# A change to a kernel

A Trainium2 kernel in Tile for eight cores. Each change is traced through the code before it is run; then its result is given, and at the end why.

## The inputs

From the reference program:

~~~python
kernel_name = 'mk_early_fusion_d1_tok_img1024_r4_4a8fe6'
~~~

The reference program's inputs, by name, type and shape, before any split over the cores:

~~~text
x: bfloat16 [16, 3, 96, 96]
txt: bfloat16 [16, 32, 256]
L0_tok_W: bfloat16 [768, 256]
L0_tok_b: bfloat16 [256]
L0_tok_cls_token: bfloat16 [1, 1, 256]
L0_tok_pos_embedding: bfloat16 [1, 37, 256]
L0_tok_gamma: bfloat16 [256]
L0_tok_beta: bfloat16 [256]
L0_attn_Wq: bfloat16 [256, 256]
L0_attn_bq: bfloat16 [256]
L0_attn_Wk: bfloat16 [256, 256]
L0_attn_bk: bfloat16 [256]
L0_attn_Wv: bfloat16 [256, 256]
L0_attn_bv: bfloat16 [256]
L0_attn_Wg: bfloat16 [256, 256]
L0_attn_bg: bfloat16 [256]
L0_attn_Wo: bfloat16 [256, 256]
L0_attn_bo: bfloat16 [256]
L0_attn_gamma: bfloat16 [256]
L0_attn_beta: bfloat16 [256]
L0_ffn_w1s: bfloat16 [256, 1024]
L0_ffn_w2s: bfloat16 [256, 1024]
L0_ffn_w3s: bfloat16 [1024, 256]
L0_ffn_W1: bfloat16 [8, 256, 1024]
L0_ffn_W2: bfloat16 [8, 256, 1024]
L0_ffn_W3: bfloat16 [8, 1024, 256]
L0_ffn_Wg: bfloat16 [256, 8]
~~~

## The kernel

This version passes the check below.

~~~python
import numpy as np
import ml_dtypes
from concourse import mybir, bass
from concourse import replica_groups as rg
from concourse.libnrt import PhysicalAddress, get_dma_mask_from_physical
BF = mybir.dt.bfloat16
F32 = mybir.dt.float32
U32 = mybir.dt.uint32
I32 = mybir.dt.int32
AF = mybir.ActivationFunctionType
OP = mybir.AluOpType
AX = mybir.AxisListType
ET = mybir.EngineType
ALL3 = ("core_a", "core_b", "hbm")
S = 69
NP = 36
NI = 37
E = 256
EPS = 1e-5
CAP = 128
CH, NCH = 92, 3
H = 64
I_ID, I_L, I_MASK, I_MEAN, I_ONE, I_PAR, I_TRI = 0, 128, 192, 261, 389, 527, 529
I_R0, I_TAB = 657, 785
I_END = 793
def input_shard_spec():
    return {"x": (ALL3, None, None, None), "txt": (ALL3, None, None)}
def _consts():
    c = np.zeros((128, I_END), np.float32)
    c[:, I_ID:I_ID + 128] = np.eye(128)
    L = np.zeros((39, 64), np.float32)
    for m in range(NP):
        L[m + 1, m] = 1.0
        L[NI, m] = 1.0
    L[0, NP] = 1.0
    L[NI + 1, NP] = 1.0
    c[:39, I_L:I_L + 64] = L
    pos = np.array([r + 1 for r in range(NP)] + [0] + list(range(NI, S)))
    t = pos[:, None]
    s = pos[None, :]
    c[:S, I_MASK:I_MASK + S] = np.where(s >= t, 0.99 ** np.maximum(s - t, 0).astype(np.float64), 0.0) * 0.25
    c[:, I_MEAN:I_MEAN + 128] = 1.0 / 256
    c[:, I_ONE:I_ONE + 138] = 1.0
    p = np.arange(128)
    c[:, I_PAR] = ((p // 16) % 2 == 0)
    c[:, I_PAR + 1] = ((p // 16) % 2 == 1)
    c[:, I_TRI:I_TRI + 128] = np.triu(np.ones((128, 128)))
    c[0, I_R0:I_R0 + 128] = 1.0
    c[0, I_TAB:I_TAB + 8] = np.arange(8) * CAP
    return c.astype(ml_dtypes.bfloat16)
def _tab():
    t = np.zeros((8, 128, 8 + NCH), np.float32)
    for r in range(8):
        for e in range(8):
            t[r, 0, e] = (e % 2) * CAP if e // 2 == r % 4 else -1.0e6
        for c in range(NCH):
            t[r, :, 8 + c] = CH * c + np.arange(128) < S * (r % 4)
    return t.astype(ml_dtypes.bfloat16)
def _phys(arm, r):
    return rg.logical_to_physical_core_id(arm.logical - arm.logical % 8 + r, arm.node_id_4)
def _target(arm, r):
    phys = _phys(arm, r)
    return PhysicalAddress.from_phys(phys, node_id=arm.node_id_4), get_dma_mask_from_physical(int(arm) % 128, int(phys) % 128)
def _incoming(arm, r):
    return bin(get_dma_mask_from_physical(int(_phys(arm, r)) % 128, int(arm) % 128)).count("1")
def kernel(tc, ins, outs):
    nc = tc.nc
    V, A, G, T, SY = nc.vector, nc.scalar, nc.gpsimd, nc.tensor, nc.sync
    out = outs[0]
    cst_d = nc.inline_tensor(_consts(), name="cst_d")
    tab_d = nc.inline_tensor(_tab(), name="tab_d")
    x = ins["x"]
    B2 = range(2)
    with tc.sbuf_pool(name="w", bufs=1) as wp, tc.sbuf_pool(name="sb", bufs=2) as sb, \
            tc.psum_pool(name="ps", bufs=1) as ps, tc.manual_schedule():
        def W(name, shape, dt=BF):
            return wp.tile(shape, dt, name=name)
        def PS(name, shape, tag, bufs, dt=F32):
            return ps.tile(shape, dt, name=name, tag=tag, bufs=bufs)
        def row1(name):
            return ins[name][:].rearrange("(o e) -> o e", o=1)
        A.preload_act_table_set("natural_log_exp_and_others")
        zt = W("zt", [128, 512])
        xt = W("xt", [112, 2, 576])
        wt = W("wt", [112, 8, E])
        brow = W("brow", [128, 5, E])
        epst = W("epst", [128, 1], F32)
        V.memset(xt[32:64].rearrange("p b w -> p (b w)").bitcast(F32), 0.0)
        V.memset(zt[:].bitcast(F32), 0.0)
        V.memset(wt[32:64].rearrange("p q e -> p (q e)").bitcast(F32), 0.0)
        V.memset(epst[:], EPS)
        V.memset(brow[:].rearrange("p a e -> p (a e)").bitcast(F32), 0.0)
        wv_ = ins["L0_tok_W"][:, :].rearrange("(c q) e -> c q e", q=16)
        def xload(c, b, eng):
            eng.dma_start(out=xt[16 * c:16 * c + 16, b].rearrange("p (h w) -> p h w", h=6),
                          in_=x[b, c].rearrange("(h p) w -> p h w", p=16))
        G.dma_start(out=wt[64:112], in_=wv_[:, 8:16])
        for c in range(3):
            for b in B2:
                xload(c, b, (SY, A)[b])
        SY.dma_start(out=wt[0:48], in_=wv_[:, 0:8])
        cst = W("cst", [128, I_END])
        R = W("R", [39, E])
        G.dma_start(out=R[0:NI], in_=ins["L0_tok_pos_embedding"][0])
        G.dma_start(out=cst[:], in_=cst_d[:, :])
        G.dma_start(out=R[NI:NI + 1], in_=row1("L0_tok_b"))
        G.dma_start(out=R[NI + 1:NI + 2], in_=ins["L0_tok_cls_token"][0])
        h = [W("h%d" % b, [S, E]) for b in B2]
        tgam = W("tgam", [101, E])
        tbet = W("tbet", [101, E])
        wr = W("wr", [128, 2, 8])
        vrow = W("vrow", [1, 2, E])
        SY.dma_start(out=tgam[:], in_=row1("L0_tok_gamma").to_broadcast([101, E]))
        SY.dma_start(out=tbet[:], in_=row1("L0_tok_beta").to_broadcast([101, E]))
        def wload(name, eng):
            t_ = W(name, [128, 2, E])
            eng.dma_start(out=t_[:], in_=ins[name][:, :].rearrange("(k p) e -> p k e", p=128))
            return t_
        wo = wload("L0_attn_Wo", SY)
        SY.dma_start(out=wr[:], in_=ins["L0_ffn_Wg"][:, :].rearrange("(k p) e -> p k e", p=128))
        wq = wload("L0_attn_Wq", SY)
        wk = wload("L0_attn_Wk", SY)
        for b in B2:
            G.dma_start(out=h[b][NI:S], in_=ins["txt"][b])
        G.dma_start(out=vrow[:, 0], in_=row1("L0_attn_gamma"))
        G.dma_start(out=vrow[:, 1], in_=row1("L0_attn_beta"))
        G.dma_start(out=brow[0:1, 4], in_=row1("L0_attn_bo"))
        for i, nm in enumerate(["bq", "bk", "bv", "bg"]):
            G.dma_start(out=brow[0:1, i], in_=row1("L0_attn_" + nm))
        wv = wload("L0_attn_Wv", SY)
        wg = wload("L0_attn_Wg", SY)
        WN = ["L0_ffn_W1", "L0_ffn_W2", "L0_ffn_W3"]
        def ffn_tiles(tag):
            return W("w1" + tag, [128, 2, 1024]), W("w2" + tag, [128, 2, 1024]), W("w3" + tag, [128, 8, E])
        def ffn_load(tiles, srcs):
            for t_, a in zip(tiles, srcs):
                SY.dma_start(out=t_[:], in_=a.rearrange("(k p) i -> p k i", p=128))
        ws = ffn_tiles("s")
        we = [ffn_tiles(str(i)) for i in range(2)]
        ffn_load(ws[0:2], [ins["L0_ffn_w%ds" % i][:, :] for i in (1, 2)])
        pid = SY.partition_id()
        mine = [[ins[n][bass.ds((pid % 4) * 2 + i, 1)].rearrange("o a b -> (o a) b") for n in WN] for i in range(2)]
        ffn_load(we[0][0:2], mine[0][0:2])
        tab = W("tab", [128, 8 + NCH])
        SY.dma_start(out=tab[:], in_=tab_d[bass.ds(pid, 1)].rearrange("o p e -> (o p) e"))
        ffn_load(we[1][0:2], mine[1][0:2])
        ffn_load([we[0][2]], [mine[0][2]])
        ident = cst[:, I_ID:I_ID + 128]
        ones = cst[:, I_ONE:I_ONE + 138]
        def warm(n, cols=512, tag="L"):
            if n:
                d = PS("dum", [128, 512], tag, 1)
                for _ in range(n):
                    T.matmul(d[:, 0:cols], zt[:, 0:128], zt[:, 0:cols], start=True, stop=True)
        def bn_(src, n, nm):
            st_ = sb.tile([n, 6], F32, name="st" + nm)
            V.bn_stats(st_[:], src)
            return st_
        def aggr(st_, n, nm):
            mv_ = sb.tile([n, 2], F32, name="mv" + nm)
            V.bn_aggr(mv_[:], st_[:])
            return mv_
        def rstd(mv_, n, nm):
            rs_ = sb.tile([n, 1], F32, name="rs" + nm)
            A.activation(rs_[:], mv_[:, 1:2], AF.Ln, bias=epst[0:n])
            A.activation(rs_[:], rs_[:], AF.Exp, scale=-0.5)
            return rs_
        mhalf = W("mhalf", [S, 1], F32)
        V.memset(mhalf[:], -0.5)
        def rstd2(mv_, nm):
            ve_ = sb.tile([S, 1], F32, name="ve" + nm)
            rs_ = sb.tile([S, 1], F32, name="rs" + nm)
            V.tensor_scalar(ve_[:], mv_[:, 1:2], EPS, None, OP.add)
            G.tensor_tensor(rs_[:], ve_[:], mhalf[:], OP.pow)
            return rs_
        def tpose(src, nm):
            pt = PS("pt" + nm, [128, 2, S + 1], "A", 2, BF)
            for k in range(2):
                T.transpose(pt[:, k, 0:S], src[:, 128 * k:128 * k + 128], ident[0:S, 0:S])
            return pt[:, :, 0:S]
        warm(9)
        V.tensor_copy(xt[64:112, 0, 0:568], xt[0:48, 0, 8:576])
        V.tensor_copy(xt[64:112, 1, 0:568], xt[0:48, 1, 8:576])
        pe_ = PS("pe", [101, E], "A", 2)
        T.matmul(pe_[0:64], cst[0:39, I_L:I_L + 64], R[:], start=True, stop=False)
        T.matmul(pe_[64:64 + NI], cst[0:39, I_L:I_L + NI], R[:], start=True, stop=False)
        for i in range(8):
            for b in B2:
                T.matmul(pe_[64 * b:64 * b + NP], xt[:, b].rearrange("p (n q) -> p n q", q=16)[:, :, i], wt[:, i], start=False, stop=(i == 7))
        pw = PS("pw", [128, 4, 128], "A", 2, BF)
        for kj in range(2):
            for ki in range(2):
                T.transpose(pw[:, 2 * kj + ki], wo[:, ki, 128 * kj:128 * kj + 128], ident)
        pm = PS("pm", [128, 24], "P", 1)
        for k in range(2):
            T.matmul(pm[:, 0:8], cst[:, I_MEAN:I_MEAN + 128], wr[:, k], start=(k == 0), stop=(k == 1))
        warm(3)
        warm(3, 256)
        woT = W("woT", [128, 2, E])
        wrf = W("wrf", [128, 2, 8], F32)
        wrp = W("wrp", [128, 2, 2, 8])
        parf = W("parf", [128, 2], F32)
        st0 = bn_(pe_[:], 101, "0")
        V.tensor_copy(parf[:], cst[:, I_PAR:I_PAR + 2])
        mv0 = aggr(st0, 101, "0")
        rs0 = rstd(mv0, 101, "0")
        A.copy(woT[:].rearrange("p a b -> p (a b)"), pw[:].rearrange("p a b -> p (a b)"))
        t0 = sb.tile([101, E], BF, name="t0")
        V.tensor_tensor(wrf[:], wr[:], pm[:, 0:8].unsqueeze(1).to_broadcast([128, 2, 8]), OP.subtract)
        V.scalar_tensor_tensor(t0[:], pe_[:], mv0[:, 0:1], tgam[:], OP.subtract, OP.mult)
        V.tensor_copy(wrp[:, 0], wrf[:])
        for b in B2:
            r = slice(64 * b, 64 * b + NI)
            V.scalar_tensor_tensor(h[b][0:NI], t0[r], rs0[r], tbet[r], OP.mult, OP.add)
        st10 = bn_(h[0][:], S, "1")
        V.tensor_tensor(wrp[:, 1], wrf[:], wrp[:, 0], OP.subtract)
        mv1 = [aggr(st10, S, "1")]
        st11 = bn_(h[1][:], S, "1")
        hT = [W("hT%d" % b, [128, 2, S]) for b in B2]
        pt = tpose(h[0], "h0")
        A.copy(hT[0][:], pt)
        rs1 = [rstd(mv1[0], S, "1")]
        warm(1)
        pt = tpose(h[1], "h1")
        warm(1)
        for ki in range(2):
            o = pm[:, 8 + 8 * ki:16 + 8 * ki]
            n = 0
            for kj in range(2):
                for z in range(2):
                    T.matmul(o, woT[:, kj, 128 * ki:128 * ki + 128], wrp[:, z, kj], start=(n == 0), stop=(n == 3))
                    n += 1
        pb = PS("pb", [128, 3, 2, 2], "sc", 2, BF)
        for vi in range(3):
            for k in range(2):
                src = brow[0:1, 4] if vi == 2 else vrow[:, vi]
                T.transpose(pb[:, vi, k, 0:1], src[:, 128 * k:128 * k + 128], ident[0:1, 0:1])
        warm(4, 256)
        mv1.append(aggr(st11, S, "1"))
        rs1.append(rstd(mv1[1], S, "1"))
        scr = W("scr", [S, 1])
        A.activation(scr[:], rs1[1][:], AF.Gelu)
        A.copy(hT[1][:], pt)
        xn = [sb.tile([S, E], BF, name="xn") for b in B2]
        xnT = [W("xnT%d" % b, [128, 2, S]) for b in B2]
        def norm1(b):
            V.tensor_scalar(xn[b][:], h[b][:], mv1[b][:, 0:1], rs1[b][:], OP.subtract, OP.mult)
            p_ = tpose(xn[b], "x%d" % b)
            warm(3, 256)
            return p_
        col = W("col", [128, 2, 2], F32)
        wwf = W("wwf", [128, 2, 2, 8], F32)
        wow = W("wow", [128, 2, 2, 2, 8])
        wog = W("wog", [128, 2, 2, E])
        boc = W("boc", [128, 2])
        pt = norm1(0)
        V.tensor_scalar(col[:], pb[:, 0:2, :, 0], 0.5, None, OP.mult)
        V.tensor_copy(boc[:], pb[:, 2, :, 0])
        V.tensor_copy(xnT[0][:], pt)
        V.tensor_scalar(xn[1][:], h[1][:], mv1[1][:, 0:1], rs1[1][:], OP.subtract, OP.mult)
        XP = W("XP", [CH, 2 * NCH, E])
        OHP = W("OHP", [CH, 2 * NCH, 8])
        Y = [W("Y%d" % i, [128, 4, E]) for i in range(2)]
        every = [W("every%d" % b, [S, 8, E]) for b in B2]
        iotaA = W("iotaA", [128, 2, 2, H])
        iotaB = W("iotaB", [S, 2, 8, H], F32)
        for p in range(2):
            G.iota(iotaA[:, p], pattern=[[CAP, 2], [1, H]], base=1 + H * p, channel_multiplier=0, allow_small_or_imprecise_dtypes=True)
        for b in B2:
            G.memset(every[b][:].rearrange("p r e -> p (r e)").bitcast(F32), 0.0)
        for p in range(2):
            G.iota(iotaB[:, p], pattern=[[CAP, 8], [1, H]], base=1 + H * p, channel_multiplier=0, allow_small_or_imprecise_dtypes=True)
        iota8 = W("iota8", [S, 8], U32)
        G.iota(iota8[:], pattern=[[1, 8]], base=0, channel_multiplier=0)
        POOL = [ET.Pool]
        coll = tc.collective(replica_groups=[list(range(8))],
                             shared_outs=[XP[:], OHP[:], Y[0][:], Y[1][:], every[0][:], every[1][:]], sems=8)
        cc = coll.__enter__()
        s_oh, s_x, s_y, s_f = cc.sems[0:2], cc.sems[2:4], cc.sems[4:6], cc.sems[6:8]
        def group(arm):
            return [arm.logical % 8 // 4 * 4 + m for m in range(4)]
        def mask_of(arm, src, ranks):
            mask_ = 0xffff
            for r in ranks:
                mask_ &= get_dma_mask_from_physical(int(_phys(arm, src)) % 128, int(_phys(arm, r)) % 128)
            return mask_
        def send(arm, ranks, sem, moves):
            pas = [_target(arm, r)[0] for r in ranks]
            pieces_ = [([src], [bass.Dst(dst, rid=pa.rid, pnc=pa.pnc, write_sem=sem.sem) for pa in pas]) for dst, src in moves]
            cc.remote_dma_fused([bass.RemoteDMATransfer(dma_engine_mask=mask_of(arm, arm.logical % 8, ranks), pieces=pieces_)])
        def arrivals(arm, senders, ranks):
            return sum(bin(mask_of(arm, r, ranks)).count("1") for r in senders)
        def send_quad(*moves):
            for arm in tc.SwitchCoreId(POOL, n=128):
                gr, me = group(arm), arm.logical % 4
                for sem, buf, src, b in moves:
                    if b is None:
                        pieces_ = [(buf[:, me], src)]
                    else:
                        pieces_, o = [], S * me
                        while o < S * (me + 1):
                            n = min(S * (me + 1), CH * (o // CH + 1)) - o
                            pieces_.append((buf[o % CH:o % CH + n, NCH * b + o // CH], src[o - S * me:o - S * me + n]))
                            o += n
                    send(arm, gr, sem, pieces_)
                for sem, buf, src, b in moves:
                    cc.wait_inc(sem, arrivals(arm, gr, gr), acquire=[buf[:] if b is None else buf[:, NCH * b:NCH * b + NCH]])
        qe = [W("qe%d" % b, [128, 2, 2, S]) for b in B2]
        kt = [W("kt%d" % b, [128, 2, S]) for b in B2]
        def qk(b):
            r = []
            for wi, w, tag in ((1, wk, "sc"), (0, wq, "B")):
                pq = PS("pq", [128, 2, S], tag, 2)
                r.append(pq)
                for m in range(2):
                    T.matmul(pq[:, m], brow[:, wi, 128 * m:128 * m + 128], ones[:, 0:S], start=True, stop=False)
                    for k in range(2):
                        T.matmul(pq[:, m], w[:, k, 128 * m:128 * m + 128], xnT[b][:, k], start=False, stop=(k == 1))
            return r
        def qsplit(b, pq):
            V.tensor_tensor(qe[b][:], pq[:].unsqueeze(1).to_broadcast([128, 2, 2, S]),
                            parf[:].unsqueeze(2).unsqueeze(3).to_broadcast([128, 2, 2, S]), OP.mult)
        pk0, pq0 = qk(0)
        pt1 = tpose(xn[1], "x1")
        A.copy(kt[0][:], pk0[:])
        pmo = pm[:, 8:24].rearrange("p (k e) -> p k e", k=2)
        for vi in range(2):
            V.tensor_tensor(wwf[:, vi], pmo, col[:, vi].unsqueeze(2).to_broadcast([128, 2, 8]), OP.mult)
        V.tensor_copy(wow[:, :, 0], wwf[:])
        V.tensor_copy(xnT[1][:], pt1)
        qsplit(0, pq0)
        pk1, pq1 = qk(1)
        A.copy(kt[1][:], pk1[:])
        mask = cst[0:S, I_MASK:I_MASK + S]
        mk = mask.unsqueeze(1).to_broadcast([S, 4, S])
        sm = [[sb.tile([S, 4, S], BF, name="sm", bufs=8) for j in range(4)] for b in B2]
        def scores(b, j, tag):
            psc = PS("psc", [S, 2, 2, S], tag, 2)
            r = slice(32 * j, 32 * j + 32)
            for m in range(2):
                T.matmul(psc[:, m], kt[b][r, m], qe[b][r, :, m], start=True, stop=True)
            return psc[:].rearrange("p m q s -> p (m q) s")
        def decay(b, j, pv_):
            V.tensor_tensor(sm[b][j][:], pv_, mk, OP.mult)
        def decay2(b, j, pv_):
            sc_ = sb.tile([S, 4, S], BF, name="scb")
            A.copy(sc_[:], pv_)
            return lambda: V.tensor_tensor(sm[b][j][:], sc_[:], mk, OP.mult)
        vt = [W("vt%d" % b, [S, E]) for b in B2]
        ge = [sb.tile([S, E], F32, name="ge") for b in B2]
        sig = [W("sig%d" % b, [S, E]) for b in B2]
        def proj1(o, b, w, bi):
            T.matmul(o, ones[:, 0:S], brow[:, bi], start=True, stop=False)
            for k in range(2):
                T.matmul(o, xnT[b][:, k], w[:, k], start=False, stop=(k == 1))
        def av(b, js):
            for j in js:
                for m in range(2):
                    for q in range(2):
                        hd = m * 8 + j * 2 + q
                        T.matmul(pr[b][:, 16 * hd:16 * hd + 16], sm[b][j][:, 2 * m + q], vt[b][:, 16 * hd:16 * hd + 16], start=True, stop=True)
        def gate1(b, pg):
            A.activation(ge[b][:], pg, AF.Tanh, scale=0.5)
            A.activation(sig[b][:], ge[b][:], AF.Identity, bias=1.0)
        for vi in (1, 0):
            for k in range(2):
                G.tensor_scalar(wog[:, vi, k], wo[:, k], col[:, vi, k:k + 1], None, OP.mult)
        p0 = scores(0, 0, "sc")
        p3 = scores(0, 3, "A")
        p1 = scores(0, 1, "sc")
        p2 = scores(0, 2, "A")
        def proj_to(b, w, bi):
            o = PS("pv", [S, E], "B", 2)
            proj1(o[:], b, w, bi)
            return o
        pv0 = proj_to(0, wv, 2)
        pg0 = proj_to(0, wg, 3)
        decay(0, 0, p0)
        d3 = decay2(0, 3, p3)
        qsplit(1, pq1)
        d2 = decay2(0, 2, p2)
        A.copy(vt[0][:], pv0[:])
        decay(0, 1, p1)
        d3()
        p0 = scores(1, 0, "sc")
        p3 = scores(1, 3, "A")
        p1 = scores(1, 1, "sc")
        p2 = scores(1, 2, "A")
        gate1(0, pg0[:])
        pv1 = proj_to(1, wv, 2)
        d2()
        V.tensor_tensor(wow[:, :, 1], wwf[:], wow[:, :, 0], OP.subtract)
        decay(1, 0, p0)
        d3 = decay2(1, 3, p3)
        d2 = decay2(1, 2, p2)
        A.copy(vt[1][:], pv1[:])
        pr = [PS("pr%d" % b, [S, E], "PL"[b], 1) for b in B2]
        av(0, (0, 1, 3, 2))
        pg1 = proj_to(1, wg, 3)
        gate1(1, pg1[:])
        decay(1, 1, p1)
        d3()
        st20 = bn_(pr[0][:], S, "2")
        d2()
        mv20 = aggr(st20, S, "2")
        rs20 = rstd2(mv20, "2")
        u = [sb.tile([S, E], BF, name="u") for b in B2]
        y = [sb.tile([S, E], BF, name="y") for b in B2]
        sigT = [W("sigT%d" % b, [128, 2, S]) for b in B2]
        yT = [W("yT%d" % b, [128, 2, S]) for b in B2]
        plg, po = [None] * 2, [None] * 2
        def proj(b):
            po[b] = PS("po", [S, E], "B", 2)
            T.matmul(po[b][:], ones[:, 0:S], brow[:, 4], start=True, stop=False)
            T.matmul(po[b][:], ident[0:S, 0:S], h[b][:], start=False, stop=False)
            for k in range(2):
                T.matmul(po[b][:], sigT[b][:, k], wog[:, 1, k], start=False, stop=False)
        def proj_y(b):
            for k in range(2):
                T.matmul(po[b][:], yT[b][:, k], wog[:, 0, k], start=False, stop=(k == 1))
        def logits(b):
            plg[b] = PS("plg", [S, 8], "sc", 2)
            for z in range(2):
                for k in range(2):
                    T.matmul(plg[b][:], boc[:, k:k + 1].to_broadcast([128, S]), wrp[:, z, k], start=(z + k == 0), stop=False)
                    T.matmul(plg[b][:], hT[b][:, k], wrp[:, z, k], start=False, stop=False)
                    T.matmul(plg[b][:], sigT[b][:, k], wow[:, 1, z, k], start=False, stop=False)
        def logits_y(b):
            for z in range(2):
                for k in range(2):
                    T.matmul(plg[b][:], yT[b][:, k], wow[:, 0, z, k], start=False, stop=(z + k == 2))
        x2 = [W("x2%d" % b, [S, E]) for b in B2]
        h2 = [W("h2%d" % b, [S, E], F32) for b in B2]
        oh = W("oh", [S, 2, 8])
        x2T = W("x2T", [128, 2, 2, S])
        mx = [sb.tile([S, 8], F32, name="mx") for b in B2]
        mi = [sb.tile([S, 8], U32, name="mi") for b in B2]
        def onehot(b):
            V.tensor_tensor(oh[:, b], iota8[:], mi[b][:, 0:1].to_broadcast([S, 8]), OP.is_equal)
        def gated(b, mv_):
            V.scalar_tensor_tensor(u[b][:], pr[b][:], mv_[:, 0:1], sig[b][:], OP.subtract, OP.mult)
        hts = W("hts", [128, 8, 2, S])
        w1s, w2s, w3s = ws
        def up(w, its, rhs, n, tag):
            pp = PS("pup", [128, len(its), n], tag[0], tag[1])
            for j, it in enumerate(its):
                for k in range(2):
                    T.matmul(pp[:, j], w[:, k, 128 * it:128 * it + 128], rhs[k], start=(k == 0), stop=(k == 1))
            return pp
        def shared_up(b, g, t1, t2):
            its = range(4 * g, 4 * g + 4)
            rhs = [x2T[:, k, b] for k in range(2)]
            return up(w1s, its, rhs, S, t1), up(w2s, its, rhs, S, t2)
        def gelu(pp, dt=BF):
            m, n = pp[0].shape[1:]
            gl = sb.tile([128, m, n], BF, name="gl%d" % (m * n), bufs=3)
            A.activation(gl[:], pp[0][:], AF.Gelu)
            return gl
        def glu(dst, pp, gl, i0=0, i1=None):
            V.tensor_tensor(dst, pp[1][:, i0:i1], gl[:, i0:i1], OP.mult)
        tri, r0 = cst[:, I_TRI:I_TRI + 128], cst[:, I_R0:I_R0 + 128]
        cn = W("cn", [CH, 8])
        q = W("q", [CH, 2, NCH, 8], F32)
        val = W("val", [CH, 2, NCH], F32)
        Sg = W("Sg", [CH, 3 * NCH, 2 * H])
        def pos_mm(b, tag):
            pp = PS("pos", [128, 2, NCH, 8], tag[0], tag[1])
            o = OHP[:, NCH * b:NCH * b + NCH]
            mm = [(pp[:], tri[0:CH], o.unsqueeze(1).to_broadcast([CH, 2, NCH, 8]))]
            mm += [(pp[:, :, d:NCH], ones[0:CH, 0:128], o[:, 0:NCH - d].unsqueeze(1).to_broadcast([CH, 2, NCH - d, 8])) for d in range(1, NCH)]
            if b:
                mm += [(pp[:], r0[0:CH], cn[:].unsqueeze(1).unsqueeze(1).to_broadcast([CH, 2, NCH, 8]))]
            mm += [(pp[:, 1], r0, tab[:, 0:8].unsqueeze(1).to_broadcast([128, NCH, 8]))]
            for i, (o_, l_, r_) in enumerate(mm):
                T.matmul(o_, l_, r_, start=(i == 0), stop=(i == len(mm) - 1))
            return pp
        def val_of(b, pp):
            o = OHP[:, NCH * b:NCH * b + NCH]
            V.scalar_tensor_tensor(q[:, b], pp[0:CH, 0], CAP + 0.5, o, OP.is_le, OP.mult)
            V.tensor_tensor(q[:, b], pp[0:CH, 1], q[:, b], OP.mult)
            V.tensor_reduce(val[:, b], q[:, b], AX.X, OP.add)
        def pick(eng, p, b):
            for c in range(NCH):
                eng.tensor_scalar(Sg[:, NCH * (p + b) + c], iotaA[0:CH, p].rearrange("p i s -> p (i s)"), val[:, b, c:c + 1], None, OP.is_equal)
        xsT = [W("xsT%d" % p, [128, 2, 2, H]) for p in range(2)]
        def gather(p):
            xs = PS("xs", [128, 2, 2, H], "A", 2)
            n = NCH * (1 + p)
            for k in range(2):
                for c in range(n):
                    T.matmul(xs[:, k].rearrange("p i s -> p (i s)"), XP[:, c, 128 * k:128 * k + 128], Sg[:, NCH * p + c], start=(c == 0), stop=(c == n - 1))
            A.copy(xsT[p][:].rearrange("p k i s -> p (k i s)"), xs[:].rearrange("p k i s -> p (k i s)"))
        ht = [[W("ht%d%d" % (p, i), [128, 8, H]) for i in range(2)] for p in range(2)]
        ys = [W("ys%d" % p, [128, E]) for p in range(2)]
        def expert_up(p, i, its=range(8)):
            rhs = [xsT[p][:, k, i] for k in range(2)]
            return up(we[i][0], its, rhs, H, ("sc", 2)), up(we[i][1], its, rhs, H, ("B", 2))
        def expert_down(p, py):
            for it in range(8):
                for i in range(2):
                    T.matmul(py[H * i:H * i + H], ht[p][i][:, it], we[i][2][:, it], start=(it == 0), stop=(it == 7))
        def own_pos(pp):
            T.matmul(pp[:], tri[0:S, 0:S], oh[:], start=True, stop=False)
            T.matmul(pp[:, 1], r0[0:CH, 0:S], cn[:], start=False, stop=False)
            for c in range(NCH):
                T.matmul(pp[:], tab[0:CH, 8 + c:9 + c].to_broadcast([CH, S]), OHP[:].rearrange("p (b c) e -> p b c e", b=2)[:, :, c], start=False, stop=(c == NCH - 1))
        own = W("own", [S, 2], F32)
        qo = W("qo", [S, 2, 8], F32)
        to = W("to", [S, 2, 8], F32)
        mxf = W("mxf", [128, 1], F32)
        mxi = W("mxi", [128, 1], I32)
        bas = W("bas", [S, 8], F32)
        G.iota(bas[:], pattern=[[CAP, 8]], base=0, channel_multiplier=0, allow_small_or_imprecise_dtypes=True)
        def own_codes(pp):
            V.scalar_tensor_tensor(qo[:], pp[:], CAP + 0.5, oh[:], OP.is_le, OP.mult)
            V.tensor_tensor(to[:], pp[:], bas[:].unsqueeze(1).to_broadcast([S, 2, 8]), OP.add)
            V.tensor_tensor(to[:], to[:], qo[:], OP.mult)
            V.tensor_reduce(own[:], to[:], AX.X, OP.add)
        ST = [W("ST%d" % i, [128, 4, S]) for i in range(3)]
        So = [W("So%d" % i, [S, 8 * H]) for i in range(3)]
        def own_sel(i, eng):
            b, p = ((0, 0), (0, 1), (1, 1))[i]
            eng.tensor_scalar(So[i][:], iotaB[:, p].rearrange("p e s -> p (e s)"), own[:, b:b + 1], None, OP.is_equal)
        def own_T(i, tag):
            pt_ = PS("pST", [128, 4, S + 1], tag[0], tag[1], BF)
            for m in range(4):
                T.transpose(pt_[:, m, 0:S], So[i][:, 128 * m:128 * m + 128], ident[0:S, 0:S])
            return pt_
        A2_, B2_, SC, P1, L1 = ("A", 2), ("B", 2), ("sc", 2), ("P", 1), ("L", 1)
        d3 = [sb.tile([S, E], BF, name="d3") for b in B2]
        def center3(b, mv_):
            V.tensor_scalar(d3[b][:], po[b][:], mv_[:, 0:1], None, OP.subtract)
        def scale3(b, rs_):
            V.tensor_scalar(x2[b][:], d3[b][:], rs_[:], None, OP.mult)
        gated(0, mv20)
        av(1, (0, 1, 3, 2))
        pt = tpose(sig[0], "s0")
        A.copy(sigT[0][:], pt)
        st21 = bn_(pr[1][:], S, "2")
        V.tensor_scalar(y[0][:], u[0][:], rs20[:], None, OP.mult)
        mv21 = aggr(st21, S, "2")
        rs21 = rstd2(mv21, "2")
        gated(1, mv21)
        proj(0)
        pt = tpose(sig[1], "s1")
        A.copy(sigT[1][:], pt)
        pt = tpose(y[0], "y0")
        A.copy(yT[0][:], pt)
        logits(0)
        proj(1)
        proj_y(0)
        logits_y(0)
        V.tensor_scalar(y[1][:], u[1][:], rs21[:], None, OP.mult)
        st30 = bn_(po[0][:], S, "3")
        pt = tpose(y[1], "y1")
        A.copy(yT[1][:], pt)
        logits(1)
        V.max(mx[0][:], plg[0][:])
        mv30 = aggr(st30, S, "3")
        V.max_index(mi[0][:], mx[0][:], plg[0][:])
        rs30 = rstd2(mv30, "3")
        onehot(0)
        send_quad((s_oh[0], OHP, oh[:, 0], 0))
        center3(0, mv30)
        proj_y(1)
        logits_y(1)
        st31 = bn_(po[1][:], S, "3")
        scale3(0, rs30)
        send_quad((s_x[0], XP, x2[0], 0))
        V.max(mx[1][:], plg[1][:])
        mv31 = aggr(st31, S, "3")
        V.max_index(mi[1][:], mx[1][:], plg[1][:])
        rs31 = rstd2(mv31, "3")
        onehot(1)
        center3(1, mv31)
        send_quad((s_oh[1], OHP, oh[:, 1], 1))
        warm(2, 512, "P")
        ptx = tpose(x2[0], "z0")
        A.copy(x2T[:, :, 0], ptx)
        A.copy(h2[0][:], po[0][:])
        warm(1, 512, "P")
        u00 = shared_up(0, 0, P1, L1)
        scale3(1, rs31)
        send_quad((s_x[1], XP, x2[1], 1))
        V.tensor_copy(we[1][2][0:1, 0, 0:1], x2[1][0:1, 0:1])
        ffn_load([we[1][2], w3s], [mine[1][2], ins["L0_ffn_w3s"][:, :]])
        ptx = tpose(x2[1], "z1")
        g00 = gelu(u00)
        A.copy(x2T[:, :, 1], ptx)
        A.copy(h2[1][:], po[1][:])
        pos0 = pos_mm(0, A2_)
        val_of(0, pos0)
        pick(V, 0, 0)
        V.tensor_scalar(cn[:], pos0[0:CH, 0, NCH - 1], float(H), None, OP.max)
        pick(G, 1, 0)
        u01 = shared_up(0, 1, SC, B2_)
        g01 = gelu(u01)
        u11 = shared_up(1, 1, SC, B2_)
        gather(0)
        g11 = gelu(u11)
        glu(hts[:, 4:8, 0], u01, g01)
        pos1 = pos_mm(1, A2_)
        glu(hts[:, 4:8, 1], u11, g11)
        val_of(1, pos1)
        e0 = expert_up(0, 0)
        pick(V, 1, 1)
        V.tensor_reduce(mxf[:], pos1[:, 0, NCH - 1], AX.X, OP.max)
        glu(hts[:, 0:4, 0], u00, g00)
        ge0 = gelu(e0)
        e1 = expert_up(0, 1)
        glu(ht[0][0][:], e0, ge0)
        V.tensor_copy(mxi[:], mxf[:])
        ge1 = gelu(e1)
        gather(1)
        u10 = shared_up(1, 0, P1, L1)
        po_ = PS("posown", [S, 2, 8], "A", 2)
        own_pos(po_)
        glu(ht[0][1][:], e1, ge1)
        own_codes(po_)
        own_sel(0, G)
        own_sel(1, G)
        g10 = gelu(u10)
        glu(hts[:, 0:4, 1], u10, g10)
        e0 = expert_up(1, 0)
        py0 = PS("py", [128, E], "A", 2)
        expert_down(0, py0)
        ge0 = gelu(e0)
        A.copy(ys[0][:], py0[:])
        send_quad((s_y[0], Y[0], ys[0][:], None))
        glu(ht[1][0][:], e0, ge0)
        own_sel(2, V)
        for g in range(2):
            e1 = expert_up(1, 1, range(4 * g, 4 * g + 4))
            ge1 = gelu(e1)
            glu(ht[1][1][:, 4 * g:4 * g + 4], e1, ge1)
        py1 = [PS("py", [128, 128], "A", 2) for k in range(2)]
        for g in range(2):
            for k in range(2):
                for it in range(4 * g, 4 * g + 4):
                    for i in range(2):
                        T.matmul(py1[k][H * i:H * i + H], ht[1][i][:, it], we[i][2][:, it, 128 * k:128 * k + 128], start=(it == 0), stop=(it == 7))
        A.copy(ys[1][:, 0:128], py1[0][:])
        V.tensor_copy(ys[1][:, 128:256], py1[1][:])
        send_quad((s_y[1], Y[1], ys[1][:], None))
        for i in range(2):
            pt = own_T(i, (P1, L1)[i])
            A.copy(ST[i][:], pt[:, :, 0:S])
        pt = own_T(2, SC)
        A.copy(ST[2][:], pt[:, :, 0:S])
        pys = PS("pys", [128, 2, 2, S], "B", 2)
        syT = W("syT", [128, 2, 2, S])
        for k in range(2):
            for it in range(8):
                T.matmul(pys[:, k], w3s[:, it, 128 * k:128 * k + 128], hts[:, it], start=(it == 0), stop=(it == 7))
        A.copy(syT[:], pys[:])
        acc = [PS("acc%d" % b, [S, E], "sc", 2) for b in B2]
        for m in range(4):
            T.matmul(acc[0][:], ST[0][:, m], Y[0][:, m], start=(m == 0), stop=False)
        for b in B2:
            for k in range(2):
                T.matmul(acc[b][:, 128 * k:128 * k + 128], syT[:, k, b], ident, start=(b == 1 and k == 0), stop=False)
        for b in B2:
            for m in range(4):
                T.matmul(acc[b][:], ST[1 + b][:, m], Y[1][:, m], start=False, stop=(m == 3))
        fin = [W("fin%d" % b, [S, E]) for b in B2]
        for b in B2:
            V.tensor_tensor(fin[b][:], acc[b][:], h2[b][:], OP.add)
        mxv = nc.values_load(mxi[96:97, 0:1], engines=[ET.PE, ET.Activation, ET.Pool, ET.SP], min_val=0, max_val=8 * S)
        with tc.If(mxv > CAP):
            ov = W("ov", [S, 2, 8], F32)
            wf = ffn_tiles("f")
            for b in B2:
                G.tensor_scalar(ov[:, b, 0:1], own[:, b:b + 1], 0.5, None, OP.is_lt)
                G.tensor_scalar(ov[:, b], oh[:, b], ov[:, b, 0:1], None, OP.mult)
            for e in range(8):
                ffn_load(wf, [ins[n][e] for n in WN])
                w1, w2, w3 = wf
                for b in B2:
                    hf = sb.tile([128, 8, S], BF, name="hf")
                    for g in range(2):
                        p1 = PS("p1", [128, 4, S], "sc", 2)
                        p2 = PS("p2", [128, 4, S], "B", 2)
                        for pp, w in ((p1, w1), (p2, w2)):
                            for j in range(4):
                                it = 4 * g + j
                                for k in range(2):
                                    T.matmul(pp[:, j], w[:, k, 128 * it:128 * it + 128], x2T[:, k, b], start=(k == 0), stop=(k == 1))
                        gl = sb.tile([128, 4, S], BF, name="glf")
                        gu = sb.tile([128, 4, S], BF, name="glu")
                        A.activation(gl[:], p1[:], AF.Gelu)
                        A.copy(gu[:], p2[:])
                        G.tensor_tensor(hf[:, 4 * g:4 * g + 4], gu[:], gl[:], OP.mult)
                    py = PS("pyf", [S, E], "L", 1)
                    for it in range(8):
                        T.matmul(py[:], hf[:, it], w3[:, it], start=(it == 0), stop=(it == 7))
                    yf = sb.tile([S, E], BF, name="yf")
                    A.mul(yf[:], py[:], ov[:, b, e:e + 1])
                    G.tensor_tensor(fin[b][:], yf[:], fin[b][:], OP.add)
        for arm in tc.SwitchCoreId(POOL, n=128):
            me = arm.logical % 8
            for b in B2:
                send(arm, [0], s_f[b], [(every[b][d:d + r1 - r0, me], fin[b][r0:r1]) for r0, r1, d in ((0, NP, 1), (NP, NI, 0), (NI, S, NI))])
            if me == 0:
                for b in B2:
                    cc.wait_inc(s_f[b], arrivals(arm, range(8), [0]), acquire=[every[b][:]])
        coll.__exit__(None, None, None)
        ov_ = out[:, :, :].rearrange("(r b) s e -> b s r e", b=2)
        for b in B2:
            SY.dma_start(out=ov_[b], in_=every[b][:])
~~~

## The check

Each version is built for the chip and then run in the instruction-level simulator with its race detector on. The run must end, and the outputs must be finite and agree with the reference within bounds. A version can fail by a data race, a semaphore race, a deadlock, NaN or inf, wrong values, a read of memory that it has not written, or a refusal by the build. The simulator fills memory that was never written with NaN and refuses most reads of bytes that still belong to an earlier tile. Tile gives a tile its slot at its first write; tiles of one tag take their slots in the order in which the code first writes them, while other ready work may be reordered; a deadlock over slots is found when the kernel is built.

## Change 1, to the kernel above

~~~diff
--- before.py
+++ after.py
@@ -80,16 +80,22 @@
         def row1(name):
             return ins[name][:].rearrange("(o e) -> o e", o=1)
         A.preload_act_table_set("natural_log_exp_and_others")
-        zt = W("zt", [128, 512])
+        zt = W("zt", [128, 256])
         xt = W("xt", [112, 2, 576])
         wt = W("wt", [112, 8, E])
         brow = W("brow", [128, 5, E])
         epst = W("epst", [128, 1], F32)
+        mhalf = W("mhalf", [S, 1], F32)
+        V.memset(wt[32:64].rearrange("p q e -> p (q e)").bitcast(F32), 0.0)
+        V.memset(zt[:].bitcast(F32), 0.0)
         V.memset(xt[32:64].rearrange("p b w -> p (b w)").bitcast(F32), 0.0)
-        V.memset(zt[:].bitcast(F32), 0.0)
-        V.memset(wt[32:64].rearrange("p q e -> p (q e)").bitcast(F32), 0.0)
         V.memset(epst[:], EPS)
+        V.memset(mhalf[:], -0.5)
         V.memset(brow[:].rearrange("p a e -> p (a e)").bitcast(F32), 0.0)
+        every = [W("every%d" % b, [S, 8, E]) for b in B2]
+        def wipe(b):
+            V.memset(every[b][:].rearrange("p r e -> p (r e)").bitcast(F32), 0.0)
+        wipe(0)
         wv_ = ins["L0_tok_W"][:, :].rearrange("(c q) e -> c q e", q=16)
         def xload(c, b, eng):
             eng.dma_start(out=xt[16 * c:16 * c + 16, b].rearrange("p (h w) -> p h w", h=6),
@@ -98,13 +104,13 @@
         for c in range(3):
             for b in B2:
                 xload(c, b, (SY, A)[b])
-        SY.dma_start(out=wt[0:48], in_=wv_[:, 0:8])
+        G.dma_start(out=wt[0:48], in_=wv_[:, 0:8])
         cst = W("cst", [128, I_END])
         R = W("R", [39, E])
+        G.dma_start(out=cst[:], in_=cst_d[:, :])
         G.dma_start(out=R[0:NI], in_=ins["L0_tok_pos_embedding"][0])
-        G.dma_start(out=cst[:], in_=cst_d[:, :])
-        G.dma_start(out=R[NI:NI + 1], in_=row1("L0_tok_b"))
-        G.dma_start(out=R[NI + 1:NI + 2], in_=ins["L0_tok_cls_token"][0])
+        SY.dma_start(out=R[NI:NI + 1], in_=row1("L0_tok_b"))
+        SY.dma_start(out=R[NI + 1:NI + 2], in_=ins["L0_tok_cls_token"][0])
         h = [W("h%d" % b, [S, E]) for b in B2]
         tgam = W("tgam", [101, E])
         tbet = W("tbet", [101, E])
@@ -144,12 +150,12 @@
         tab = W("tab", [128, 8 + NCH])
         SY.dma_start(out=tab[:], in_=tab_d[bass.ds(pid, 1)].rearrange("o p e -> (o p) e"))
         ffn_load(we[1][0:2], mine[1][0:2])
-        ffn_load([we[0][2]], [mine[0][2]])
         ident = cst[:, I_ID:I_ID + 128]
         ones = cst[:, I_ONE:I_ONE + 138]
         def warm(n, cols=512, tag="L"):
+            n, cols = n * (1 + cols // 512), min(cols, 256)
             if n:
-                d = PS("dum", [128, 512], tag, 1)
+                d = PS("dum", [128, 256], tag, 1)
                 for _ in range(n):
                     T.matmul(d[:, 0:cols], zt[:, 0:128], zt[:, 0:cols], start=True, stop=True)
         def bn_(src, n, nm):
@@ -165,8 +171,6 @@
             A.activation(rs_[:], mv_[:, 1:2], AF.Ln, bias=epst[0:n])
             A.activation(rs_[:], rs_[:], AF.Exp, scale=-0.5)
             return rs_
-        mhalf = W("mhalf", [S, 1], F32)
-        V.memset(mhalf[:], -0.5)
         def rstd2(mv_, nm):
             ve_ = sb.tile([S, 1], F32, name="ve" + nm)
             rs_ = sb.tile([S, 1], F32, name="rs" + nm)
@@ -181,12 +185,15 @@
         warm(9)
         V.tensor_copy(xt[64:112, 0, 0:568], xt[0:48, 0, 8:576])
         V.tensor_copy(xt[64:112, 1, 0:568], xt[0:48, 1, 8:576])
+        wipe(1)
         pe_ = PS("pe", [101, E], "A", 2)
-        T.matmul(pe_[0:64], cst[0:39, I_L:I_L + 64], R[:], start=True, stop=False)
-        T.matmul(pe_[64:64 + NI], cst[0:39, I_L:I_L + NI], R[:], start=True, stop=False)
+        T.matmul(pe_[0:64], zt[:, 0:64], zt[:], start=True, stop=False)
+        T.matmul(pe_[64:64 + NI], zt[:, 0:NI], zt[:], start=True, stop=False)
         for i in range(8):
             for b in B2:
-                T.matmul(pe_[64 * b:64 * b + NP], xt[:, b].rearrange("p (n q) -> p n q", q=16)[:, :, i], wt[:, i], start=False, stop=(i == 7))
+                T.matmul(pe_[64 * b:64 * b + NP], xt[:, b].rearrange("p (n q) -> p n q", q=16)[:, :, i], wt[:, i], start=False, stop=False)
+        T.matmul(pe_[0:64], cst[0:39, I_L:I_L + 64], R[:], start=False, stop=True)
+        T.matmul(pe_[64:64 + NI], cst[0:39, I_L:I_L + NI], R[:], start=False, stop=True)
         pw = PS("pw", [128, 4, 128], "A", 2, BF)
         for kj in range(2):
             for ki in range(2):
@@ -209,19 +216,34 @@
         V.tensor_tensor(wrf[:], wr[:], pm[:, 0:8].unsqueeze(1).to_broadcast([128, 2, 8]), OP.subtract)
         V.scalar_tensor_tensor(t0[:], pe_[:], mv0[:, 0:1], tgam[:], OP.subtract, OP.mult)
         V.tensor_copy(wrp[:, 0], wrf[:])
-        for b in B2:
+        pb = PS("pb", [128, 3, 2, 2], "sc", 2, BF)
+        for vi in range(3):
+            for k in range(2):
+                src = brow[0:1, 4] if vi == 2 else vrow[:, vi]
+                T.transpose(pb[:, vi, k, 0:1], src[:, 128 * k:128 * k + 128], ident[0:1, 0:1])
+        col = W("col", [128, 2, 2], F32)
+        for vi in range(2):
+            V.tensor_scalar(col[:, vi], pb[:, vi, :, 0], (-0.5, 0.5)[vi], None, OP.mult)
+        wog = W("wog", [128, 2, 2, E])
+        def wog_(vi):
+            for k in range(2):
+                G.tensor_scalar(wog[:, vi, k], wo[:, k], col[:, vi, k:k + 1], None, OP.mult)
+        wog_(1)
+        def h_of(b):
             r = slice(64 * b, 64 * b + NI)
             V.scalar_tensor_tensor(h[b][0:NI], t0[r], rs0[r], tbet[r], OP.mult, OP.add)
+        h_of(0)
         st10 = bn_(h[0][:], S, "1")
         V.tensor_tensor(wrp[:, 1], wrf[:], wrp[:, 0], OP.subtract)
         mv1 = [aggr(st10, S, "1")]
+        rs1 = [rstd(mv1[0], S, "1")]
+        h_of(1)
         st11 = bn_(h[1][:], S, "1")
         hT = [W("hT%d" % b, [128, 2, S]) for b in B2]
-        pt = tpose(h[0], "h0")
-        A.copy(hT[0][:], pt)
-        rs1 = [rstd(mv1[0], S, "1")]
+        pth = [None] * 2
+        pth[0] = tpose(h[0], "h0")
         warm(1)
-        pt = tpose(h[1], "h1")
+        pth[1] = tpose(h[1], "h1")
         warm(1)
         for ki in range(2):
             o = pm[:, 8 + 8 * ki:16 + 8 * ki]
@@ -230,46 +252,38 @@
                 for z in range(2):
                     T.matmul(o, woT[:, kj, 128 * ki:128 * ki + 128], wrp[:, z, kj], start=(n == 0), stop=(n == 3))
                     n += 1
-        pb = PS("pb", [128, 3, 2, 2], "sc", 2, BF)
-        for vi in range(3):
-            for k in range(2):
-                src = brow[0:1, 4] if vi == 2 else vrow[:, vi]
-                T.transpose(pb[:, vi, k, 0:1], src[:, 128 * k:128 * k + 128], ident[0:1, 0:1])
-        warm(4, 256)
-        mv1.append(aggr(st11, S, "1"))
-        rs1.append(rstd(mv1[1], S, "1"))
+        warm(2, 256)
         scr = W("scr", [S, 1])
-        A.activation(scr[:], rs1[1][:], AF.Gelu)
-        A.copy(hT[1][:], pt)
+        A.activation(scr[:], rs1[0][:], AF.Gelu)
+        for b in B2:
+            A.copy(hT[b][:], pth[b])
         xn = [sb.tile([S, E], BF, name="xn") for b in B2]
         xnT = [W("xnT%d" % b, [128, 2, S]) for b in B2]
+        wwf = W("wwf", [128, 2, 2, 8], F32)
+        wow = W("wow", [128, 2, 2, 2, 8])
+        boc = W("boc", [128, 2])
         def norm1(b):
             V.tensor_scalar(xn[b][:], h[b][:], mv1[b][:, 0:1], rs1[b][:], OP.subtract, OP.mult)
-            p_ = tpose(xn[b], "x%d" % b)
-            warm(3, 256)
-            return p_
-        col = W("col", [128, 2, 2], F32)
-        wwf = W("wwf", [128, 2, 2, 8], F32)
-        wow = W("wow", [128, 2, 2, 2, 8])
-        wog = W("wog", [128, 2, 2, E])
-        boc = W("boc", [128, 2])
-        pt = norm1(0)
-        V.tensor_scalar(col[:], pb[:, 0:2, :, 0], 0.5, None, OP.mult)
+        norm1(0)
+        mv1.append(aggr(st11, S, "1"))
         V.tensor_copy(boc[:], pb[:, 2, :, 0])
-        V.tensor_copy(xnT[0][:], pt)
-        V.tensor_scalar(xn[1][:], h[1][:], mv1[1][:, 0:1], rs1[1][:], OP.subtract, OP.mult)
+        rs1.append(rstd2(mv1[1], "1"))
+        wog_(0)
+        pt0 = tpose(xn[0], "x0")
+        warm(2, 256)
+        V.tensor_copy(xnT[0][:], pt0)
+        pmo = pm[:, 8:24].rearrange("p (k e) -> p k e", k=2)
+        for vi in range(2):
+            V.tensor_tensor(wwf[:, vi], pmo, col[:, vi].unsqueeze(2).to_broadcast([128, 2, 8]), OP.mult)
+        V.tensor_copy(wow[:, :, 0], wwf[:])
+        norm1(1)
         XP = W("XP", [CH, 2 * NCH, E])
         OHP = W("OHP", [CH, 2 * NCH, 8])
         Y = [W("Y%d" % i, [128, 4, E]) for i in range(2)]
-        every = [W("every%d" % b, [S, 8, E]) for b in B2]
         iotaA = W("iotaA", [128, 2, 2, H])
         iotaB = W("iotaB", [S, 2, 8, H], F32)
         for p in range(2):
             G.iota(iotaA[:, p], pattern=[[CAP, 2], [1, H]], base=1 + H * p, channel_multiplier=0, allow_small_or_imprecise_dtypes=True)
-        for b in B2:
-            G.memset(every[b][:].rearrange("p r e -> p (r e)").bitcast(F32), 0.0)
-        for p in range(2):
-            G.iota(iotaB[:, p], pattern=[[CAP, 8], [1, H]], base=1 + H * p, channel_multiplier=0, allow_small_or_imprecise_dtypes=True)
         iota8 = W("iota8", [S, 8], U32)
         G.iota(iota8[:], pattern=[[1, 8]], base=0, channel_multiplier=0)
         POOL = [ET.Pool]
@@ -307,10 +321,10 @@
                     cc.wait_inc(sem, arrivals(arm, gr, gr), acquire=[buf[:] if b is None else buf[:, NCH * b:NCH * b + NCH]])
         qe = [W("qe%d" % b, [128, 2, 2, S]) for b in B2]
         kt = [W("kt%d" % b, [128, 2, S]) for b in B2]
-        def qk(b):
+        def qk(b, tk):
             r = []
-            for wi, w, tag in ((1, wk, "sc"), (0, wq, "B")):
-                pq = PS("pq", [128, 2, S], tag, 2)
+            for wi, w, tag, n in ((1, wk) + tk, (0, wq, "B", 2)):
+                pq = PS("pq", [128, 2, S], tag, n)
                 r.append(pq)
                 for m in range(2):
                     T.matmul(pq[:, m], brow[:, wi, 128 * m:128 * m + 128], ones[:, 0:S], start=True, stop=False)
@@ -320,17 +334,6 @@
         def qsplit(b, pq):
             V.tensor_tensor(qe[b][:], pq[:].unsqueeze(1).to_broadcast([128, 2, 2, S]),
                             parf[:].unsqueeze(2).unsqueeze(3).to_broadcast([128, 2, 2, S]), OP.mult)
-        pk0, pq0 = qk(0)
-        pt1 = tpose(xn[1], "x1")
-        A.copy(kt[0][:], pk0[:])
-        pmo = pm[:, 8:24].rearrange("p (k e) -> p k e", k=2)
-        for vi in range(2):
-            V.tensor_tensor(wwf[:, vi], pmo, col[:, vi].unsqueeze(2).to_broadcast([128, 2, 8]), OP.mult)
-        V.tensor_copy(wow[:, :, 0], wwf[:])
-        V.tensor_copy(xnT[1][:], pt1)
-        qsplit(0, pq0)
-        pk1, pq1 = qk(1)
-        A.copy(kt[1][:], pk1[:])
         mask = cst[0:S, I_MASK:I_MASK + S]
         mk = mask.unsqueeze(1).to_broadcast([S, 4, S])
         sm = [[sb.tile([S, 4, S], BF, name="sm", bufs=8) for j in range(4)] for b in B2]
@@ -342,10 +345,10 @@
             return psc[:].rearrange("p m q s -> p (m q) s")
         def decay(b, j, pv_):
             V.tensor_tensor(sm[b][j][:], pv_, mk, OP.mult)
-        def decay2(b, j, pv_):
-            sc_ = sb.tile([S, 4, S], BF, name="scb")
+        def decay2(b, j, pv_, eng):
+            sc_ = sb.tile([S, 4, S], BF, name="scb", bufs=4)
             A.copy(sc_[:], pv_)
-            return lambda: V.tensor_tensor(sm[b][j][:], sc_[:], mk, OP.mult)
+            return lambda: eng.tensor_tensor(sm[b][j][:], sc_[:], mk, OP.mult)
         vt = [W("vt%d" % b, [S, E]) for b in B2]
         ge = [sb.tile([S, E], F32, name="ge") for b in B2]
         sig = [W("sig%d" % b, [S, E]) for b in B2]
@@ -361,49 +364,55 @@
                         T.matmul(pr[b][:, 16 * hd:16 * hd + 16], sm[b][j][:, 2 * m + q], vt[b][:, 16 * hd:16 * hd + 16], start=True, stop=True)
         def gate1(b, pg):
             A.activation(ge[b][:], pg, AF.Tanh, scale=0.5)
+        def gate2(b):
             A.activation(sig[b][:], ge[b][:], AF.Identity, bias=1.0)
-        for vi in (1, 0):
-            for k in range(2):
-                G.tensor_scalar(wog[:, vi, k], wo[:, k], col[:, vi, k:k + 1], None, OP.mult)
-        p0 = scores(0, 0, "sc")
-        p3 = scores(0, 3, "A")
-        p1 = scores(0, 1, "sc")
-        p2 = scores(0, 2, "A")
         def proj_to(b, w, bi):
             o = PS("pv", [S, E], "B", 2)
             proj1(o[:], b, w, bi)
             return o
+        pk0, pq0 = qk(0, ("sc", 2))
         pv0 = proj_to(0, wv, 2)
+        A.copy(kt[0][:], pk0[:])
+        qsplit(0, pq0)
+        pt1 = tpose(xn[1], "x1")
+        A.copy(xnT[1][:], pt1)
+        A.copy(vt[0][:], pv0[:])
+        p0 = scores(0, 0, "sc")
+        p2 = scores(0, 2, "A")
         pg0 = proj_to(0, wg, 3)
+        pk1, pq1 = qk(1, ("L", 1))
+        p1 = scores(0, 1, "sc")
+        p3 = scores(0, 3, "A")
         decay(0, 0, p0)
-        d3 = decay2(0, 3, p3)
+        d2 = decay2(0, 2, p2, G)
+        d2()
+        A.copy(kt[1][:], pk1[:])
         qsplit(1, pq1)
-        d2 = decay2(0, 2, p2)
-        A.copy(vt[0][:], pv0[:])
+        d3 = decay2(0, 3, p3, V)
+        gate1(0, pg0[:])
         decay(0, 1, p1)
         d3()
+        pv1 = proj_to(1, wv, 2)
         p0 = scores(1, 0, "sc")
+        p2 = scores(1, 2, "A")
+        p1 = scores(1, 1, "sc")
         p3 = scores(1, 3, "A")
-        p1 = scores(1, 1, "sc")
-        p2 = scores(1, 2, "A")
-        gate1(0, pg0[:])
-        pv1 = proj_to(1, wv, 2)
+        d2 = decay2(1, 2, p2, G)
         d2()
-        V.tensor_tensor(wow[:, :, 1], wwf[:], wow[:, :, 0], OP.subtract)
+        A.copy(vt[1][:], pv1[:])
+        d3 = decay2(1, 3, p3, V)
         decay(1, 0, p0)
-        d3 = decay2(1, 3, p3)
-        d2 = decay2(1, 2, p2)
-        A.copy(vt[1][:], pv1[:])
+        gate2(0)
         pr = [PS("pr%d" % b, [S, E], "PL"[b], 1) for b in B2]
-        av(0, (0, 1, 3, 2))
+        av(0, (0, 2, 1, 3))
         pg1 = proj_to(1, wg, 3)
         gate1(1, pg1[:])
+        st20 = bn_(pr[0][:], S, "2")
         decay(1, 1, p1)
+        mv20 = aggr(st20, S, "2")
         d3()
-        st20 = bn_(pr[0][:], S, "2")
-        d2()
-        mv20 = aggr(st20, S, "2")
         rs20 = rstd2(mv20, "2")
+        V.tensor_tensor(wow[:, :, 1], wwf[:], wow[:, :, 0], OP.subtract)
         u = [sb.tile([S, E], BF, name="u") for b in B2]
         y = [sb.tile([S, E], BF, name="y") for b in B2]
         sigT = [W("sigT%d" % b, [128, 2, S]) for b in B2]
@@ -437,8 +446,10 @@
         mi = [sb.tile([S, 8], U32, name="mi") for b in B2]
         def onehot(b):
             V.tensor_tensor(oh[:, b], iota8[:], mi[b][:, 0:1].to_broadcast([S, 8]), OP.is_equal)
-        def gated(b, mv_):
-            V.scalar_tensor_tensor(u[b][:], pr[b][:], mv_[:, 0:1], sig[b][:], OP.subtract, OP.mult)
+        def center(dst, src, mv_):
+            A.activation(dst[:], src[:], AF.Identity, bias=mv_[:, 0:1], scale=-1.0)
+        def gated(b, rs_):
+            V.scalar_tensor_tensor(y[b][:], u[b][:], rs_[:], sig[b][:], OP.mult, OP.mult)
         hts = W("hts", [128, 8, 2, S])
         w1s, w2s, w3s = ws
         def up(w, its, rhs, n, tag):
@@ -528,29 +539,28 @@
             return pt_
         A2_, B2_, SC, P1, L1 = ("A", 2), ("B", 2), ("sc", 2), ("P", 1), ("L", 1)
         d3 = [sb.tile([S, E], BF, name="d3") for b in B2]
-        def center3(b, mv_):
-            V.tensor_scalar(d3[b][:], po[b][:], mv_[:, 0:1], None, OP.subtract)
         def scale3(b, rs_):
-            V.tensor_scalar(x2[b][:], d3[b][:], rs_[:], None, OP.mult)
-        gated(0, mv20)
-        av(1, (0, 1, 3, 2))
+            V.tensor_scalar(x2[b][:], d3[b][:], rs_[:], -1.0, OP.mult, OP.mult)
+        center(u[0], pr[0], mv20)
+        av(1, (0, 2, 1, 3))
+        gate2(1)
         pt = tpose(sig[0], "s0")
         A.copy(sigT[0][:], pt)
+        gated(0, rs20)
         st21 = bn_(pr[1][:], S, "2")
-        V.tensor_scalar(y[0][:], u[0][:], rs20[:], None, OP.mult)
         mv21 = aggr(st21, S, "2")
         rs21 = rstd2(mv21, "2")
-        gated(1, mv21)
+        center(u[1], pr[1], mv21)
         proj(0)
         pt = tpose(sig[1], "s1")
+        pty = tpose(y[0], "y0")
+        A.copy(yT[0][:], pty)
         A.copy(sigT[1][:], pt)
-        pt = tpose(y[0], "y0")
-        A.copy(yT[0][:], pt)
         logits(0)
-        proj(1)
         proj_y(0)
         logits_y(0)
-        V.tensor_scalar(y[1][:], u[1][:], rs21[:], None, OP.mult)
+        proj(1)
+        gated(1, rs21)
         st30 = bn_(po[0][:], S, "3")
         pt = tpose(y[1], "y1")
         A.copy(yT[1][:], pt)
@@ -559,9 +569,9 @@
         mv30 = aggr(st30, S, "3")
         V.max_index(mi[0][:], mx[0][:], plg[0][:])
         rs30 = rstd2(mv30, "3")
+        center(d3[0], po[0], mv30)
         onehot(0)
         send_quad((s_oh[0], OHP, oh[:, 0], 0))
-        center3(0, mv30)
         proj_y(1)
         logits_y(1)
         st31 = bn_(po[1][:], S, "3")
@@ -572,7 +582,7 @@
         V.max_index(mi[1][:], mx[1][:], plg[1][:])
         rs31 = rstd2(mv31, "3")
         onehot(1)
-        center3(1, mv31)
+        center(d3[1], po[1], mv31)
         send_quad((s_oh[1], OHP, oh[:, 1], 1))
         warm(2, 512, "P")
         ptx = tpose(x2[0], "z0")
@@ -582,8 +592,8 @@
         u00 = shared_up(0, 0, P1, L1)
         scale3(1, rs31)
         send_quad((s_x[1], XP, x2[1], 1))
-        V.tensor_copy(we[1][2][0:1, 0, 0:1], x2[1][0:1, 0:1])
-        ffn_load([we[1][2], w3s], [mine[1][2], ins["L0_ffn_w3s"][:, :]])
+        V.tensor_copy(we[0][2][0:1, 0, 0:1], x2[1][0:1, 0:1])
+        ffn_load([we[0][2], we[1][2], w3s], [mine[0][2], mine[1][2], ins["L0_ffn_w3s"][:, :]])
         ptx = tpose(x2[1], "z1")
         g00 = gelu(u00)
         A.copy(x2T[:, :, 1], ptx)
@@ -593,6 +603,8 @@
         pick(V, 0, 0)
         V.tensor_scalar(cn[:], pos0[0:CH, 0, NCH - 1], float(H), None, OP.max)
         pick(G, 1, 0)
+        for p in range(2):
+            G.iota(iotaB[:, p], pattern=[[CAP, 8], [1, H]], base=1 + H * p, channel_multiplier=0, allow_small_or_imprecise_dtypes=True)
         u01 = shared_up(0, 1, SC, B2_)
         g01 = gelu(u01)
         u11 = shared_up(1, 1, SC, B2_)
~~~

### Trace

1. The hunks, in order.
- `zt` shrinks to [128, 256]. `mhalf` and `every` move to the top. The memsets are reordered, and `wipe(b)` zeroes `every[b]` on the Vector engine instead of GpSimd.
- `wt[0:48]` goes to the G queue, and rows 37 and 38 of `R` to SY. The first load of `we[0][2]` is removed.
- `warm` splits 512 columns into two matmuls of 256.
- `pe_` opens with zero matmuls, and the bias matmuls come last.
- `pb`, `col` and `wog` move up. `col[:, 0]` becomes -0.5 gamma.
- `rs1[1]` uses `rstd2`. `pth` keeps both transposes, and the work on `wwf` and `wow[:, :, 0]` moves earlier.
- `iotaB` moves down. `qk` takes a tag, and `pk1` uses tag L.
- The attention order changes. `decay2` takes an engine, and `scb` gets 4 bufs.
- `gate2` is split off. `center` on ScalarE replaces subtractions. `gated` and `scale3` change.
- The late weight load now covers `we[0][2]`, `we[1][2]` and `w3s`.

2. Does any use of `zt` run past 256 columns? `warm(9)` gives n = 9·2 = 18, cols = 256. `warm(3, 256)` gives n = 3·1, cols 256. `d` is [128, 256], 1 KiB of a bank. The `pe_` openers read `zt[:, 0:64]`, `zt[:, 0:NI]` and `zt[:]`. All of these fit, and `V.memset(zt[:]...)` is written before them.

3. Is the new `pe_` accumulation right? The two openers write rows 0-63 and 64-100 with start=True, covering quadrants 0-1 and 2-3. The Trainium skill's PSUM page says the first_mm flag clears only the bank over the quadrants written, so the second opener leaves the first group's bits alone. Patch matmuls i = 0 to 7 then add to rows 0-35 and 64-99 with start=False. The last pair adds the L·R term to rows 0-63 and 64-100 with stop=True. The sum is the old one plus zero, and all 101 rows are written before `bn_(pe_[:], 101, "0")`.

4. Are the bytes of `xt`, `wt` and `R` complete? `wt` rows 32-63 are zeroed and rows 0-47 and 64-111 loaded, so rows 48-63 keep zero. `R` rows 0-36 come from G, rows 37 and 38 from SY: 39 rows. The overlap of rows 32-47 between memset and DMA is a tracked write-after-write. Nothing is left unwritten.

5. Does `every` remain safe against remote writes? Both wipes precede `coll.__enter__()`, which lists `every[0][:], every[1][:]` as shared outs. The old memsets also preceded it, but on Pool. The writer is now Vector, so entry must wait across engines; the code of entry is not printed. The tiles are named there and the writes are tracked accesses earlier in program order, so nothing printed exposes an ordering gap.

6. Signs: `center` computes -src + mean. So `u` = -(pr - m), and `y = u * rs * sig` is negative. `y` reaches `wog[:, 0]` and `wow[:, 0]`. `wog[:, 0]` uses `col[:, 0]`, now -0.5 gamma, and `wwf[:, 0]` multiplies by the same column. Two minus signs cancel. `sigT` meets `col[:, 1]` = 0.5 beta, unchanged. For x2, `d3` is mean - po, and `scale3` multiplies by rs and -1.0. The signs agree in all three places, including the router logits.

7. Operands. `center` reads PSUM on ScalarE with a [S, 1] fp32 SBUF bias: legal. The `d2` closure on GpSimd reads `sc_`, SBUF, and `mk`, SBUF from `cst`; no PSUM operand reaches GpSimd. `wog_` on G reads `wo` and `col`, both SBUF. `rstd2` on `mv1[1]` has `mhalf` set at the top. `pb` columns are written one bf16 at a time; the skill says an odd transpose zeroes the other half word, and `pb` has the last dim 2 with only index 0 read.

8. Tag A: pe, pw, pth0, pth1, pt0, pt1, p2, p3, p2', p3'. pth0 waits for `t0`, and pth1 for the `woT` copy; both precede on their queues. pt0 waits for the hT[0] copy, which follows only `rs1[0]` and the Gelu on `scr`. V's `norm1(0)` needs `rs1[0]`, issued earlier on A. pt1 needs the hT[1] copy; p2 the xnT[0] copy on V; p3 the xnT[1] copy on A. None of those readers waits on a later PE instruction.

9. Tag sc: pb, pk0, p0, p1, p0', p1'. p0 needs `boc` and `col` read, both early on V. p1 needs the kt[0] copy, first on A in this section. p0' needs `decay(0, 0, p0)`, and p1' needs `decay(0, 1, p1)`. On V the order is qsplit(0), decay(0,0), qsplit(1), decay(0,1). `qsplit(1)` needs pq1, which PE issues before scores(0,1). No cycle.

10. Tag B: pq0, pv0, pg0, pq1, pv1, pg1, po0, po1. pg0 waits for qsplit(0). pq1 waits for the vt[0] copy. Does A reach that copy first? Its order is kt0, xnT1, vt0, scb(0,2), kt1, scb(0,3), gate1(0). xnT1 needs only tpose(xn[1]), issued by PE before pg0. pv1 and pg1 between them wait for gate1(0) and qsplit(1); gate1(0) needs scb(0,3), whose scores PE issued before pv1. po0 waits for vt[1], po1 for gate1(1). All resolve.

11. Tags L and P: dum tiles, then pk1, then pr[1] in L; pk1 is released by the kt[1] copy, and no `warm` with tag L stands between. In P, `pm` is released by the wwf reads, now earlier than av(0), whose pr[0] follows.

12. The later section. A: center u0, gate2(1), sigT0, center u1, yT0, sigT1. `center(u[1]...)` needs mv21, from av(1), which PE issues before s0. y0's transpose takes s0's slot, freed by the sigT0 copy; the yT0 copy before sigT1 is harmless because s1 holds the other slot. y1 takes y0's slot after the yT0 copy, and `proj(1)` needs sigT1, behind yT0 on A. `gate2(0)` precedes tpose(sig[0]), and gate2(1) precedes s1. V's `st20` needs av(0), which needs sm[0] and vt[0] from earlier V, G and A work.

13. Names and late loads. The lambda `d3` is called twice before the tile list `d3` replaces it. `we[0][2]` gets one element from V, then the DMA over the whole tile, and `expert_down` reads it later. `iotaB` is written on G before `own_sel(0, G)`. `scb` has four slots for four tiles; SBUF growth is about 1 KiB less 512 bytes, far from a question.

14. Weighing: slots, signs, written bytes and operands all close. `rs1[1]` by pow and the changed rounding of `y` are small, with only a faint risk for the router's choice. The riskiest new access is the Vector wipe of `every` against remote writes, closed by `shared_outs=[XP[:], ..., every[0][:], every[1][:]]` after both wipes. The forecast is that the version passes.

Verdict before the run: it passes the check (chance of passing: 84 in 100).

### Result

The version passed the check.

## Why change 1 passed

A near version read memory that it had not written, or went out of bounds:

~~~text
concourse.bass_interp.WorkerFailure: Worker process crashed during simulation: 2 (exit code 1), 3 (exit code 1), 4 (exit code 1)
Worker 2 raised RuntimeError: Attempt to read data for sbuf tensor every0_343 (id: 66) accessed memory that's uninitialized
(The other workers' errors are in this exception's `raised`, and on stderr.)
~~~

From that version to this one:

~~~diff
--- before.py
+++ after.py
@@ -93,4 +93,8 @@
         V.memset(mhalf[:], -0.5)
         V.memset(brow[:].rearrange("p a e -> p (a e)").bitcast(F32), 0.0)
+        every = [W("every%d" % b, [S, 8, E]) for b in B2]
+        def wipe(b):
+            V.memset(every[b][:].rearrange("p r e -> p (r e)").bitcast(F32), 0.0)
+        wipe(0)
         wv_ = ins["L0_tok_W"][:, :].rearrange("(c q) e -> c q e", q=16)
         def xload(c, b, eng):
@@ -182,4 +186,5 @@
         V.tensor_copy(xt[64:112, 0, 0:568], xt[0:48, 0, 8:576])
         V.tensor_copy(xt[64:112, 1, 0:568], xt[0:48, 1, 8:576])
+        wipe(1)
         pe_ = PS("pe", [101, E], "A", 2)
         T.matmul(pe_[0:64], zt[:, 0:64], zt[:], start=True, stop=False)
@@ -276,5 +281,4 @@
         OHP = W("OHP", [CH, 2 * NCH, 8])
         Y = [W("Y%d" % i, [128, 4, E]) for i in range(2)]
-        every = [W("every%d" % b, [S, 8, E]) for b in B2]
         iotaA = W("iotaA", [128, 2, 2, H])
         iotaB = W("iotaB", [S, 2, 8, H], F32)
~~~

The weak place is `every`. Only logical core 0 receives: the end sends with `send(arm, [0], s_f[b], ...)` and only `if me == 0` announces arrivals. Yet every core runs `SY.dma_start(out=ov_[b], in_=every[b][:])`. On core 0 the pieces cover rows 1 to 36, 0 and 37 to 68, all 69 rows for all eight senders. On the other seven cores no remote write arrives, so their bytes must come from the local zero fill.

The change removes the Pool memsets of `every` and replaces them with `wipe(0)` and `wipe(1)` on the Vector engine, ahead of `coll.__enter__()`.

The near version allocates `every` but has neither wipe, and its diff shows no other memset of it. Its message fits: worker 2 read `every0` "uninitialized", with workers 3 and 4 crashing too. `wipe(0)` writes exactly those bytes before the read; `wipe(1)` does the same for `every[1]`, which the printed message does not reach. The message does not name the instruction, but the final output DMA is the only read of `every` in the printed code. The deciding rule is the check's refusal of a read of unwritten memory; who writes comes from the code.

On a chip. No chip run of this version is shown, and a pass in the simulator leaves that open.

The trace in hindsight. The forecast was right, but the reasons closed only part of the real risk. Step 5 came nearest. It asked about `every` against remote writes and settled order, resting partly on entry code that it said "is not printed". It did not ask who fills `every` on the seven cores that receive nothing, though the final DMA reads it there. Step 14 chose the right access, for ordering rather than for unwritten bytes. The recounts hold: 18 warm matmuls, 39 rows of `R`, 101 rows of `pe_`, the tag A, B and sc releases, and the signs. Step 4's "Nothing is left unwritten" is false for `xt`: columns 568 to 575 of its rows 64 to 111 are never written. That is harmless, because the patch matmuls read no column past 35·16 + 7 = 567. The pass settles the entry-order doubt and the pow and rounding doubts for the simulator only.

To carry over. When a change moves or replaces the zero fill of a buffer that only one core receives into but every core reads, check that the fill still runs on the cores that receive nothing.
